# A change to a kernel

A Trainium2 kernel in raw Bass. Each change is traced through the code before it is run; then its result is given, and at the end why.

## The inputs

From the reference program:

~~~python
kernel_name = 'mk_cond_resid_d2_seqx_r2_36115d'
_drawn_inputs = setup_inputs
def setup_inputs(seed: int=0):
    np.random.seed(seed)
    _w = jnp.asarray
    def _rec_inputs():
        import jax
        import jax.numpy as jnp
        _rk = jax.random.key(seed)
        x = -7.109e-05 + 0.9999 * jax.random.normal(jax.random.fold_in(_rk, 1), (32, 128, 1024), jnp.float32)
        _lenS = 128 - jax.random.randint(jax.random.fold_in(_rk, 7), (32,), 0, max(1, 128 // 4) + 1, jnp.int32)
        _lenS2 = 128 - jax.random.randint(jax.random.fold_in(_rk, 8), (32,), 0, max(1, 128 // 4) + 1, jnp.int32)
        itok_B_1_198 = jax.random.randint(jax.random.fold_in(_rk, 11), (32,), 1, 199, jnp.int32)
        cond_1 = jax.random.uniform(jax.random.fold_in(_rk, 12), (32, 1), jnp.float32, 0.0, 1.37214)
        return (x, itok_B_1_198, cond_1)
    x, itok_B_1_198, cond_1 = _rec_inputs()
    def _L0_cond_setup():
        import jax, jax.numpy as jnp
        import numpy as np
        B, C, T = (128, 128, 1024)
        S, D = (200, 128)
        key = jax.random.key(seed)
        k1, k2, k3 = jax.random.split(key, 3)
        x = jax.random.normal(k1, (B, C, T), dtype=jnp.float32)
        conditions = jax.random.randint(k2, (B,), 0, S, dtype=jnp.int64)
        weights = jax.random.normal(k3, (S, C, D), dtype=jnp.float32) / jnp.sqrt(jnp.float32(C))
        return {'x': x, 'conditions': conditions, 'weights': weights}
    _L0_cond_all = _L0_cond_setup()
    _L0_cond_in = {k: v for k, v in _L0_cond_all.items() if k in ('weights',)}
    del _L0_cond_all
    def _L1_cond_setup():
        import jax, jax.numpy as jnp
        import numpy as np
        B, S, D_MODEL, NHEAD = (4, 1024, 1024, 16)
        HEAD_DIM = D_MODEL // NHEAD
        key = jax.random.key(seed)
        ks = jax.random.split(key, 6)
        scale = 1.0 / np.sqrt(D_MODEL)
        return {'hidden_states': jax.random.normal(ks[0], (B, S, D_MODEL), dtype=jnp.float32), 'attention_precision': jax.random.uniform(ks[1], (B, 1, 1), dtype=jnp.float32, minval=0.5, maxval=2.0), 'Wq': jax.random.normal(ks[2], (D_MODEL, D_MODEL), dtype=jnp.float32) * scale, 'Wk': jax.random.normal(ks[3], (D_MODEL, D_MODEL), dtype=jnp.float32) * scale, 'Wv': jax.random.normal(ks[4], (D_MODEL, D_MODEL), dtype=jnp.float32) * scale, 'Wo': jax.random.normal(ks[5], (D_MODEL, D_MODEL), dtype=jnp.float32) * scale}
    _L1_cond_all = _L1_cond_setup()
    _L1_cond_in = {k: v for k, v in _L1_cond_all.items() if k in ('Wq', 'Wk', 'Wv', 'Wo')}
    del _L1_cond_all
    return {'x': x, 'itok_B_1_198': itok_B_1_198, 'cond_1': cond_1, 'L0_cond_weights': _L0_cond_in['weights'], 'L1_cond_Wq': _L1_cond_in['Wq'], 'L1_cond_Wk': _L1_cond_in['Wk'], 'L1_cond_Wv': _L1_cond_in['Wv'], 'L1_cond_Wo': _L1_cond_in['Wo']}
def setup_inputs(seed=0):
    import zlib
    import numpy as np
    out = dict(_drawn_inputs(seed))
    spreads = {}
    factors = {}
    for name, (base, spread) in spreads.items():
        noise = np.random.default_rng([zlib.crc32(name.encode()), seed]).standard_normal(out[name].shape)
        drawn = base * np.exp(spread * noise) if base else spread * noise
        out[name] = jnp.asarray(drawn.astype(out[name].dtype))
    for name, factor in factors.items():
        out[name] = (out[name] * factor).astype(out[name].dtype)
    return out
~~~

## The kernel

This version passes the check below. Parts that the changes do not touch are left out, as marked.

~~~python
from contextlib import ExitStack
import numpy as np
import concourse.bass as bass
from concourse import mybir
B, S, D, H, HD = 32, 128, 1024, 16, 64
GB = 4
NG = B // GB
T = GB * S
DC = D // 128
NC = 4
NW = 200
NEG = -3.0e38
# ... lines 13 to 29 left out
    def put(self, t, item):
        self.due.setdefault(round(t * TICK), []).append(item)
    def __call__(self, tick):
        return self.due.get(tick, ())
def cond_attention(nc, x, idx, cond, w0, wq, wk, wv, wo, mask_d, ident_d, out):
# ... lines 35 to 46 left out
    with ExitStack() as ctx:
# ... lines 48 to 55 left out
        beta = sb("beta", [128, B])
# ... lines 57 to 149 left out
        SC2 = ctx.enter_context(nc.psum_tensor("p_SC", [128, 2, 512], f32))
# ... lines 151 to 155 left out
        pe_sc, pe_pv = sem("scores"), sem("values")
# ... lines 157 to 173 left out
        dve_s, dve_m, act_e, dve_r = sem("masked"), sem("row_max"), sem("exp"), sem("row_recip")
# ... lines 175 to 202 left out
        step_at, sc_at, pv_at = At(), At(), At()
# ... lines 204 to 209 left out
        order, bank_of, before = [], {}, {}
# ... lines 211 to 251 left out
                l0_x1.put(q + 0.75, (bb, h))
                if turned_by_dve(bb):
                    l0_turn.put(p + (10.5, 14)[h], (bb, h))
                    l0_move.put(p + (11.5, 15)[h], (bb, h))
                    x_high.put(p + 17.5 + 0.75 * h, (bb, h))
                    x_low.put(p + 18.5 + 0.75 * h, (bb, h))
                else:
                    l0_b.put(q + 5, (bb, h))
                    l0_X.put(q + (6.5, 5.75)[h], (bb, h))
                    l0_XL.put(q + (8.25, 6.75)[h], (bb, h))
        l0_wi.put(-8, 0)
        l0_wh.put(-6.5, 0)
        l0_wl.put(-6, 0)
        for h in range(2):
            l0_xh.put(-10 + h, (0, h))
            l0_xl.put(-9.5 + h, (0, h))
            l0_a.put(-5.5 + h, (0, h))
            l0_x1.put(-4 + h, (0, h))
            l0_b.put(-3 + h, (0, h))
            l0_X.put(-2 + 0.75 * h, (0, h))
            l0_XL.put(-1.5 + h, (0, h))
        for b in range(1, GB):
            plan_l0(b, 8 * b - 9)
        for p in range(2, NP):
            t = T_SEV + PAIR * (p - 2)
            plan_l0_pair(2 * p, t - 30)
            plan_l0_pair(2 * p + 1, t - 16)
        T_load, T_add, T_high, T_low = At(), At(), At(), At()
        Z_add, S_high, S_low, r_at, g_at, P_at = (At() for _ in range(6))
        for c in range(4):
            T_load.put((10, 13, 30, 39)[c], c)
            for i in range(4):
                t = (24, 33, 42, 51)[c] + i
                T_add.put(t, (c, i))
                T_high.put(t + 1, (c, i))
                T_low.put(t + 2, (c, i))
        for p in range(2, NP):
            t = T_SEV + PAIR * (p - 2)
            X_store.put(t - 4, p)
            for i in range(4):
                Z_add.put(t + (-4.5, -3, -1.25, 0.25)[i], (p, i))
                S_high.put(t + (-1.25, 6, 9.5, 13.5)[i], (p, i))
                S_low.put(t + (-0.25, 7, 10.5, 14.5)[i], (p, i))
            for i in range(7):
                for d in range(4):
                    P_at.put(t + 4 * i + d, (p, i, d))
            r_at.put(t + 4.25, p)
            for i, d in enumerate((8, 16, 20, 24, 28)):
                g_at.put(t + d + 0.25, (p, i))
            for i, d in enumerate((12, 21, 25, 29)):
                n = 2 * GB + 4 * (p - 2) + i
                if i == 0:
                    v_ev.put(t + d + 0.25, n)
                v_store.put(t + d + 1.25, n)
        for p in range(2):
            X_store.put((27, 48)[p], p)
        def quiet(cell):
            return T_ATT + 16 * cell + 21 + 9.5
        p_load, p_split, W_load = At(), At(), At()
        for m in range(16):
            t = T_SEV + PAIR * (2 + m // 2) + (10.5, 23.25)[m % 2]
            p_load.put(t - 9, m)
            p_split.put(t, m)
        for m in range(16, 32):
            p_load.put(quiet(1) - 22 + 11 * (m - 16) if m < 18 else quiet(m - 16) + 2.5, m)
            p_split.put(quiet(m - 14), m)
        for t, item in ((-19.75, (0, 0)), (-11.75, (1, 0)), (-10.5, (0, 1)), (-4, (1, 1)), (3, (0, 2)), (10, (1, 2))):
            W_load.put(T_ATT + t, item)
        for j in range(NGRP):
            t0 = T_ATT + STEPS * j
            for c in range(NC):
                n = 4 * j + c
                for i, kind in enumerate("qk"):
                    block(kind, n)
                    for d in range(DC):
                        step_at.put(t0 + 16 * c + 8 * i + d, (kind, n, d))
                done = t0 + 16 * c + 8
                late = 2.5 if n else 0
                q_ev.put(done + late, n)
                ql_ev.put(done + late + 1, n)
                done += 8
                kh_ev.put(done + 0.25, n)
                kl_ev.put(done + 1, n)
# ... lines 335 to 341 stand in the diff
                for k in range(2):
                    P = 2 * n + k
                    recip_at.put(a + 4 + 2 * k, P)
                    norm_at.put(a + 4.25 + 2 * k, P)
                    turn_at.put(a + 7.5 + 1.5 * k, P)
                    last = n == 4 * NGRP - 1
                    half_at.put(a + (20 if last else 25.25) + 0.5 * k, P)
                    ptl_at.put(a + (20.75 if last else 26) + 1.5 * k, P)
                    v = a + (27.25 + 3.25 * k if last else 29 + 4.5 * k)
                    own = v + (1.75 if n >= 4 * NGRP - 2 else (1.75, 8.5)[k])
                    for z in range(2):
                        pv_at.put(v, 2 * P + z)
                    other_at.put(v + 0.75, P)
                    own_at.put(own, P)
                    at_at.put(own + 1.25, P)
            if j and j != NG:
                for i in range(8):
                    X_load.put(t0 - STEPS + ((25.5, 41.5)[i // 4] if j in (1, NG + 1) else (9.5, 25.5, 41.5)[i // 3]), (j, i))
            for k in range(2):
                V_load.put(t0 + ((-11, 2.75)[k] if j == 0 else -38.5 + 16 * k if j == NG else -6.5), (j, k))
            for u in range(GB):
                v_split.put(t0 + ((17, 19, 27.75, 28.75)[u] if j == 0 else 3.75 + u + 14 * (u // 2)), (j, u))
        t = T_ATT + STEPS * (NG - 1)
        for d, item in ((41.5, (2, 1)), (41.5, (2, 0)), (57.5, (3, 1)), (57.5, (2, 2)), (73.5, (3, 2)), (73.5, (3, 0))):
            W_load.put(t + d, item)
        W1_load = At()
        for n in range(2):
            W1_load.put(t + 9.5 + 16 * n, n)
        for b in range(GB):
            t = T_END + (-70.5, -54.5, -38.5, -22.5)[b]
            y_load.put(t, b)
            y_high.put(t + (11.75 if b == 0 else 10), b)
            y_low.put(t + 12.75, b)
        turns = [(b, half) for half in (1, 0) for b in range(GB)]
        x1_load = At()
        for o in range(N_OUT):
            x1_load.put(T_END + ((-4, -4, 8, 10)[o] if o < 4 else 8 * o - 20), o)
        O_PLACE = (0, 1, 2, 3, 0, 1, 3, 2)
        O_load, O_add, O_split, O_fetch = At(), At(), At(), At()
        def O_cell(m):
            return quiet(18 + m if m < 10 else 26 + m)
        for c in range(4):
            for place, k in ((0, 6), (1, 5), (3, 7), (2, 7)):
                O_load.put(O_cell(8 * (c - 1) + k) + 2 if c else quiet(17) + 3, (c, place))
            for k in range(8):
                O_split.put(O_cell(8 * c + k), (c, k))
                if k >= 4:
                    O_add.put(O_cell(8 * c + k) - 6, (c, k))
        for k, high, low in ((3, -38.5, -54.5), (1, -22.5, -22.5), (0, -6.5, -6.5), (5, 8, 8), (2, 9.5, 9.5),
                             (6, 26.5, 26.5), (4, 38.5, 38.5), (7, 46, 46)):
            O_fetch.put(T_END + high, (k, 0))
            O_fetch.put(T_END + low, (k, 1))
        yp_load, xp_load, S_add, A_high, A_low, R_at, f_at, c_at, x_at, o_store = (At() for _ in range(10))
        for q in range(NPAIR):
            t = T_PAIR + PAIR * q
            early = t - PAIR
            yp_load.put(T_END + (24, 24.25)[q] if q < 2 else t - PAIR - 8, q)
            xp_load.put(t + 5 if q == 0 else t - PAIR + 8, q)
            for i in range(4):
                S_add.put(early + (1, 3, 7, 12)[i], (q, i))
            for i in range(7):
                A_high.put(early + (1, 2, 3, 5.5, 6.5, 10, 15)[i], (q, i))
                A_low.put(early + (2, 3, 4, 6.5, 7.5, 11, 16.5)[i], (q, i))
                R_at.put(t + 4 * i, (q, i))
            f_at.put(t + 4.25, q)
            for i, d in enumerate((8, 12, 16, 20, 24, 28)):
                c_at.put(t + d + 0.25, (q, i))
                if i in (1, 3, 4, 5):
                    o_store.put(t + d + 1, (q, i))
            for i, d in enumerate((11, 13, 17.5) if q == 0 else (5, 10, 17.5)):
                x_at.put(t + d, (q, i))
        for o in range(N_OUT):
            block("o", o)
        def four(tile):
            return tile.rearrange("p (k s) -> p k s", k=4)
        def x_slot(bb):
            return 3 if bb == 3 else bb % 3
        def x_tile(bb):
            if bb == 3:
                return XR[:, 0:4, :].rearrange("p d s -> p (d s)")
# ... lines 422 to 601 left out
        def three(bank, lh, ll, rh, rl, first, last, goes_on=False):
# ... lines 603 to 675 left out
        def pe_scores(U):
# ... lines 677 to 687 left out
            mm.then_inc(pe_sc, 1)
# ... lines 689 to 769 left out
        def pe_program():
            pe_zeros(18)
            for tick in range(T_START * TICK, (T_OUT + 4) * TICK):
# ... lines 773 to 787 left out
                for U in sc_at(tick):
# ... lines 789 to 850 left out
        def act_program():
            for tick in range(T_START * TICK, (T_OUT + 4) * TICK):
# ... lines 853 to 904 left out
                for n in kh_ev(tick):
                    act.wait_ge(pe_k, n + 1)
                    if n:
                        act.wait_ge(pe_sc, 4 * n)
# ... lines 909 to 911 left out
                for n in q_ev(tick):
                    act.wait_ge(pe_q, n + 1)
                    if n:
                        act.wait_ge(pe_sc, 4 * n)
# ... lines 916 to 1013 left out
            elif i == 1:
                dve.tensor_tensor(GA[:, 2, :], bank, GA[:, 0, :], ALU.add).then_inc(dve_g, 1)
            else:
                n = 2 * GB + 4 * k + i - 1
                if i == 2:
                    dve.wait_ge(dve_g, 5 * k + 2)
                dve.wait_ge(s_V[n % 4], 16 * (n // 4))
                dve.tensor_tensor(v_slot(n), bank, GA[:, (2, 0, 1)[i - 2], :], ALU.add).then_inc(dve_g, 1)
        def dve_program():
            dve.wait_ge(l_ix, 16)
            dve.tensor_scalar(ix2[:], ix[:], 0, NW, ALU.is_lt, ALU.mult).then_inc(dve_ix, 1)
            dve.wait_ge(dve_ix, 1)
            dve.tensor_tensor(ix[:], ix[:], ix2[:], ALU.add).then_inc(dve_ix, 1)
            dve.wait_ge(dve_ix, 2)
            dve.tensor_scalar(ix2[:], ix[:], 0, NW - 1, ALU.max, ALU.min).then_inc(dve_ix, 1)
            for tick in range(T_START * TICK, (T_OUT + 4) * TICK):
                if tick == 8 * TICK:
                    dve.wait_ge(l_cond, 16)
                    dve.tensor_scalar(beta[:], beta[:], 4.0, HD ** -0.5, ALU.min, ALU.mult).then_inc(dve_beta, 1)
                for bb, h in l0_xl(tick):
                    if bb >= GB:
                        continue
                    dve.wait_ge(act_xh, 2 * bb + h + 1)
                    dve.tensor_tensor(xl[h][:], x_tile(bb)[:, h * 512:(h + 1) * 512], xh[h][:].bitcast(f32), ALU.subtract).then_inc(dve_xl, 1)
                for p, i in g_at(tick):
                    dve_gather(p, i)
                for bb, h in l0_XL(tick):
                    dve_X_half(bb, h)
                for bb, h in l0_turn(tick):
                    dve.wait_ge(act_x1, 2 * bb + 2)
                    n = half_turns(bb, h)
                    if n == 1:
                        dve.wait_ge(dve_TL, 16)
                    else:
                        wait_moved(dve, bb if h else max(k for k in range(bb) if turned_by_dve(k)), 1 - h)
                    half = x_tile(bb).rearrange("p (c j e) -> p j c e", j=4, e=32)[:, 2 * h:2 * h + 2]
                    dve.transpose(TT[:], half).then_inc(dve_tt, 1)
                for bb, h in l0_move(tick):
                    dve.wait_ge(dve_tt, half_turns(bb, h))
                    if h == 0:
                        wait_x_free(dve, bb)
                    for i, j in moves(bb, h, dve):
                        dve.tensor_copy(move_to(bb, i, j), move_from(i, j)).then_inc(dve_XR, 1)
                for bb, h in x_low(tick):
                    p, b = divmod(bb, 2)
                    dve.wait_ge(act_X, 2 * bb + h + 1)
                    chunks = slice(h * 4, h * 4 + 4)
                    dve.tensor_tensor(x_place(XLP, bb, chunks), raw_x(p, b, h), x_place(XHP, bb, chunks).bitcast(f32), ALU.subtract).then_inc(dve_X, 1)
                for p, i in S_low(tick):
                    s = S_ORDER[i]
                    dve.wait_ge(act_S, 4 * (p - 2) + i + 1)
                    dve.tensor_tensor(four(SL[:, s, :]), x_sum(s), four(SH[:, s, :]).bitcast(f32), ALU.subtract).then_inc(dve_S, 1)
                for wi in w_low(tick):
                    high, low = wv_tile(wi)
                    dve.wait_ge(act_w, wi + 1)
                    dve.tensor_tensor(low, W0[wi // 8][:, wi % 8, :], high.bitcast(f32), ALU.subtract).then_inc(dve_w, 1)
                for c, i in T_add(tick):
                    left, right = ((1, 0), (3, 1), (3, 0), (2, 3))[i]
                    raw = raw_wv(c)
                    if i:
                        dve.wait_ge(dve_T, 4 * c + i)
                    else:
                        dve.wait_ge(l_T[c % 2], 64 * (c // 2 + 1))
                    dve.tensor_tensor(raw[T_PLACE[i]], raw[left], raw[right], ALU.subtract).then_inc(dve_T, 1)
                for c, i in T_low(tick):
                    dve.wait_ge(act_T, 4 * c + i + 1)
                    high, low = WSH[T_SLOT[i]][:, c, :], WSL[T_SLOT[i]][:, c, :]
                    dve.tensor_tensor(low, raw_wv(c)[T_PLACE[i]], high.bitcast(f32), ALU.subtract).then_inc(dve_TL, 1)
                for m in p_split(tick - TICK):
                    raw, high, low = qk_piece(m)
                    dve.wait_ge(act_p, m + 1)
                    dve.tensor_tensor(low, raw, high.bitcast(f32), ALU.subtract).then_inc(dve_p, 1)
                for n in kl_ev(tick):
                    dve.wait_ge(act_k, n + 1)
                    dve.tensor_tensor(KL[:], PJ[bank_of["k", n]][:], KH[:].bitcast(f32), ALU.subtract).then_inc(dve_k, 1)
                for n in ql_ev(tick):
                    dve.wait_ge(act_q, n + 1)
                    dve.tensor_tensor(QL[:], PJ[bank_of["q", n]][:], QH[:].bitcast(f32), ALU.subtract).then_inc(dve_q, 1)
                for U in mask_at(tick):
                    n, u = divmod(U, GB)
# ... lines 1094 to 1100 stand in the diff
                    dve.scalar_tensor_tensor(
                        out=PP[:, u], in0=SC2[:, :, 128 * u:128 * u + 128], scalar=beta[:, bb:bb + 1],
                        in1=mask[:].unsqueeze(1).to_broadcast([128, 2, 128]), op0=ALU.mult, op1=ALU.add).then_inc(dve_s, 1)
                for U in mask_at(tick):
                    u = U % GB
                    dve.wait_ge(dve_s, U + 1)
                    dve.tensor_reduce(st[:, 0, u, :], PP[:, u], AX, ALU.max, negate=True).then_inc(dve_m, 1)
                for P in recip_at(tick):
                    u = 2 * (P % 2)
                    dve.wait_ge(act_e, 4 * P + 4)
                    dve.reciprocal(st[:, 2, u:u + 2, :], st[:, 1, u:u + 2, :]).then_inc(dve_r, 1)
                for P in turn_at(tick):
                    dve_turn(P)
                for P in own_at(tick):
                    k = P % 2
                    dve.wait_ge(act_c, 2 * P + 2)
                    if P >= 2 * (4 * NGRP - 1):
                        dve.wait_ge(pe_sc, GB * 64)
                    elif P >= 2:
                        dve.wait_ge(s_at[k], 16 * (P // 2))
                    for h in range(2):
                        r = slice(64 * h, 64 * h + 64)
                        both = PV2[r, :, 256 * h:256 * h + 256].rearrange("p u (a q) -> p u q a", a=2)
                        dve.tensor_reduce(at_tile(P)[r], both, AX, ALU.add).then_inc(dve_M, 1)
                for c, k in O_split(tick - TICK):
                    m = 8 * c + k
                    dve.wait_ge(act_O, m + 1)
                    if m:
                        dve.wait_ge(dve_O, m)
                    dve.tensor_tensor(OL[:], wo_rows(O_PLACE[k]), OH[:].bitcast(f32), ALU.subtract).then_inc(dve_O, 1)
                for q, i in A_low(tick):
                    dve.wait_ge(act_A, 7 * q + i + 1)
                    ah, al = operand(q, i)
                    dve.tensor_tensor(al, raw_operand(q, i), ah.bitcast(f32), ALU.subtract).then_inc(dve_A, 1)
                for q, i in c_at(tick):
                    dve.wait_ge(pe_R, 7 * q + i + 2)
                    bank = p_bank(q, i + 1)[:]
                    if i == 0:
                        dve.wait_ge(act_f, q + 1)
                        if q:
                            dve.wait_ge(pool_x, 3 * q)
                        else:
                            dve.wait_ge(s_at[1], 16 * 64)
                        dve.tensor_tensor(LATE[:, 1, :], bank, LATE[:, 0, :], ALU.add).then_inc(dve_c, 1)
                    elif i == 2:
                        if q == 0:
                            dve.wait_ge(s_out[2], 32)
                        dve.tensor_tensor(LATE[:, 2, :], bank, LATE[:, 0, :], ALU.add).then_inc(dve_c, 1)
                    else:
                        b, half = {1: (0, 0), 3: (1, 1), 4: (1, 0), 5: (0, 1)}[i]
                        if i == 1:
                            dve.wait_ge(l_xp[q % 2], 32 * (q // 2 + 1))
                        else:
                            dve.wait_ge(pool_x, 3 * q + {3: 3, 4: 1, 5: 2}[i])
                        dve.tensor_tensor(x1_half(q, b, half), bank, x1_half(q, b, half), ALU.add).then_inc(dve_c, 1)
                if T_END * TICK <= tick < T_PAIR * TICK and tick % (DC * TICK) == DC * TICK - 1:
                    o = (tick - T_END * TICK) // (DC * TICK)
                    dve.wait_ge(pe_o, o + 1)
                    dve.wait_ge(l_x1[o % 4], 16 * (o // 4 + 1))
                    dve.tensor_tensor(out_tile(o), PJ[bank_of["o", o]][:], out_tile(o), ALU.add).then_inc(dve_out, 1)
        def pool_x_sum(p, i):
            k = p - 2
            a11, a12, a21, a22 = raw_x(p, 0, 0), raw_x(p, 0, 1), raw_x(p, 1, 0), raw_x(p, 1, 1)
            if i == 0:
                wait_moved(pool, 2 * p + 1, 1)
                if k:
                    pool.wait_ge(dve_S, 4 * (k - 1) + 3)
                else:
                    pool.wait_ge(dve_TL, 16)
                pool.tensor_tensor(x_sum(0), a21, a22, ALU.add).then_inc(pool_Z, 1)
            elif i == 1:
                pool.wait_ge(pool_Z, 4 * k + 1)
                pool.tensor_tensor(x_sum(1), x_sum(0), a11, ALU.subtract).then_inc(pool_Z, 1)
            elif i == 2:
                pool.wait_ge(pool_Z, 4 * k + 2)
                if turned_by_dve(2 * p + 1):
                    pool.wait_ge(dve_X, 4 * p + 3)
                pool.tensor_tensor(x_sum(2), a11, a21, ALU.subtract).then_inc(pool_Z, 1)
            else:
                if k:
# ... lines 1181 to 1366 left out
        def sp_load_x1(o):
            b, half = turns[o]
            if o < 4:
# ... lines 1370 to 1372 left out
                if o >= 2:
                    sp.wait_ge(pe_sc, GB * 64)
# ... lines 1375 to 1426 left out
        def sp_load_pair(q):
# ... lines 1428 to 1434 left out
            done = NG + 2 + q // 2
            sp_wait_at(done)
# ... lines 1437 to 1566 left out
~~~

## The check

Each version is built for the chip and then run in the instruction-level simulator with its race detector on. The run must end, and the outputs must be finite and agree with the reference within bounds. A version can fail by a data race, a semaphore race, a deadlock, NaN or inf, wrong values, a read of memory that it has not written, or a refusal by the build. The simulator fills memory that was never written with NaN and refuses most reads of bytes that still belong to an earlier tile. The race detector takes semaphore waits and drains, with what follows from them, as order. Queue order serves between TensorE's matmuls and transposes, except in the row-tile case below; on another engine it does not order a compute instruction's write after an earlier compute instruction's read, whatever the distance. It also counts as data races, when nothing orders them, two engines on one PSUM bank and 32-partition quadrant, reads included; two matmuls from different row tiles of one tiling mode into one bank and quadrant; and two Pool instructions in which different Q7 cores both read or both write the same 16 partitions, the cores being counted from each operand's start partition. A wait on an engine's compute instruction covers its earlier compute instructions. Most reads of SBUF or PSUM bytes last written under another tensor's name are refused, padding included.

## Change 1, to the kernel above

~~~diff
--- before.py
+++ after.py
@@ -335,7 +335,7 @@
                 a = done + 5
                 for u in range(GB):
                     k = u // 2
-                    sc_at.put(a, GB * n + u)
+                    sc_at.put(a + k, GB * n + u)
                     mask_at.put(a + 1 + 2 * k, GB * n + u)
                     exp_at.put(a + (2, 3, 4, 5)[u], GB * n + u)
                 move_at.put(a + 10, n)
@@ -1094,7 +1094,7 @@
                     bb = GROUP[n // NC] * GB + u
                     if n and u == 0:
                         dve.wait_ge(dve_t, 2 * n)
-                    dve.wait_ge(pe_sc, GB * n + GB)
+                    dve.wait_ge(pe_sc, GB * n + 2 * (u // 2) + 2)
                     if U == 0:
                         dve.wait_ge(l_mask, 16)
                         dve.wait_ge(dve_beta, 1)
~~~

### Trace

1. Hunk 1 moves the scores of u = 2, 3 from tick a to tick a + 1 in PE's program (`sc_at`, consumed by `pe_scores`, destination `SC2`, semaphore `pe_sc`). Hunk 2 lowers DVE's wait on `pe_sc` before the masking read of `SC2` from 4n + 4 to 4n + 2 for u = 0, 1, and leaves 4n + 4 for u = 2, 3. No shape, tile, operand or increment changes.

2. Schedule, first cell. With j = 0, c = 0, n = 0, `done` becomes T_ATT + 16 and a = T_ATT + 21. Scores U = 0, 1 sit at a and U = 2, 3 now at a + 1. `mask_at` has U = 0, 1 at a + 1 and U = 2, 3 at a + 3. Middle cell n = 5: U = 20, 21 at a, 22, 23 at a + 1. Last cell n = 63: U = 252, 253, then 254, 255. Every put still occurs, in rising U, so `pe_sc` counts 1 to 256 as before.

3. Can the late scores lock the queues? `kh_ev` and `q_ev` of cell n + 1 wait `pe_sc` >= 4(n + 1). The next cell's first such event, `q_ev`, is at 16 + 8 + 2.5 ticks from t0 for n + 1 = 1; the moved scores are at 16 + 6. They precede in plan order the event that needs them, and the K event comes later still. DVE's first mask for n needs only the scores at a. From these lines no cycle appears. The waits inside `pe_scores` are partly left out.

4. Do the lowered counts cover the data? U = 4n: 4n + 2 + 0; U = 4n + 1: the same; U = 4n + 2 and 4n + 3: 4n + 4. For n = 5 that is 22, 22, 24, 24. Each `mm.then_inc(pe_sc, 1)` is on a matmul, and matmuls complete in order, so a value of 22 means U = 20 and 21 are landed. The bytes DVE reads are therefore complete, and the read of never-written or stale values is excluded by count.

5. Which banks does the read touch? `SC2` is `[128, 2, 512]` fp32. One index of the middle dim is 512 × 4 = 2048 bytes, one bank. The mask reads `SC2[:, :, 128 * u:128 * u + 128]`: columns 0 to 127 of both banks for u = 0, 128 to 255 for u = 1, 256 to 383 and 384 to 511 for u = 2, 3. So the four u are column slices of the same two banks, across all four quadrants. The scores of u = 2, 3 must be written to columns 256 to 511 of those same two banks, since the mask reads them there.

6. Is DVE's read of u = 0, 1 ordered with PE's write of u = 2, 3? Formerly the wait for 4n + 4 put every write of the cell ahead of the first read. Now, at n = 0, DVE passes at `pe_sc` = 2, then the mask and beta waits, and issues `scalar_tensor_tensor` on columns 0 to 127 of both banks, then 128 to 255. PE at a + 1 issues U = 2, 3 into columns 256 to 511. DVE does not wait for these. The reverse edge would need a PE wait that covers DVE's first two masks, such as one on `dve_s` >= 4n + 2, before U = 4n + 2; the change adds none, and the printed tail of `pe_scores` shows only the increment. In the old order all four scores shared tick a ahead of the masks, and the first masks waited for all of them, so such a wait would have deadlocked the passing code. This excludes a hidden edge in the unchanged function.

7. Does distance in columns help? The Trainium skill's PSUM page says TensorE writing and VectorE reading one bank and 32-partition quadrant collide even at disjoint columns. The check counts this pair as a data race. The tick plan only sets queue positions; it is not an order between engines.

8. Accumulation bits: a fresh group at u = 2 may clear bits in the bank, but the u = 0, 1 groups are complete by PE order, and clearing leaves data. This does not change the numbers.

9. The second half: masks U = 4n + 2, 4n + 3 wait for 4n + 4, when no score of the cell remains. The next cell's first score needs the older reads finished, by waits untouched here. The same overlap as in step 6 repeats in all 64 cells.

10. Weighing: counts cover the data and no cycle is visible, but DVE reads two banks while PE may write them, with no order either way. The forecast is a PSUM bank conflict reported by the race detector, most likely at the first cell.

Verdict before the run: it fails with a data race (chance of passing: 3 in 100).

### Result

The version failed with a data race.

~~~text
PsumBankConflict: PSUM bank conflict (core 0): DVE READ(p_SC) and the earlier PE WRITE(p_SC) both use PSUM bank 3, partitions 0-31, and nothing orders them: the earlier instruction is PE instruction #1831 and engine DVE is only synchronized with PE instructions through #1817.
Prior Instruction I-14526 :  PE Matmult out=[dt.float32@p_SC_set+384:[[1024, 128], [1, 128]]] in=[dt.float32r@t_KH_set+384:[[512, 64], [1, 128]], dt.float32r@t_QL_set+384:[[512, 64], [1, 128]]] start_tensor_calc=False stop_tensor_calc=True tile_size=(64, 128) tile_position=(0, 0) 
Current Instruction I-5302 : DVE TensorScalarPtr wait:S[beta]>=1 out=[dt.float32@t_PP_set:[[1024, 128], [1, 256]]] in=[dt.float32@p_SC_set:[[1024, 128], [512, 2], [1, 128]], dt.float32@t_beta_set+28:[[32, 128], [1, 1]], dt.float32@t_mask_set:[[128, 128], [0, 2], [1, 128]]] op0=AluOpType.mult reverse0=False op1=AluOpType.add reverse1=False apply_transpose=False is_tensor_scalar_addr=False is_scalar_tensor_tensor=True is_tensor_tensor_scan=False negate_second_output=False  update:S[masked]++1
~~~

## Trying a fix

Steps 5 to 7 found this fault. PE instruction #1831, writing `p_SC_set+384`, is the u = 3 score; the DVE read at `p_SC_set` is mask u = 0. DVE knows PE only through #1817, yet both use bank 3. PE must wait for `dve_s` before U = 4n + 2.

~~~diff
--- before.py
+++ after.py
@@ -336,5 +336,5 @@
                 for u in range(GB):
                     k = u // 2
-                    sc_at.put(a + k, GB * n + u)
+                    sc_at.put(a + 2 * k, GB * n + u)
                     mask_at.put(a + 1 + 2 * k, GB * n + u)
                     exp_at.put(a + (2, 3, 4, 5)[u], GB * n + u)
@@ -675,4 +675,6 @@
                 mm.then_inc(pe_P, 1)
         def pe_scores(U):
+            if U % GB == 2:
+                nc.tensor.wait_ge(dve_s, U)
             n, u = divmod(U, GB)
             cols = slice(u * 128, (u + 1) * 128)
~~~

At U = 4n + 2 the wait for `dve_s` >= U covers both first masks; the second masks still wait for 4n + 4, so PE and DVE alternate on the banks. Scores at a + 2 follow masks at a + 1 and precede `q_ev` at a + 5.5, so the printed plan shows no cycle. The remaining risk is a left-out wait that turns this edge into a deadlock, which seems unlikely. Chance of passing: 87 in 100.

The patched version passed the check.

The run confirms that the `dve_s` wait cures the race and does not deadlock; the patched version was not run on a chip. Both lowered counts stay. Given up is any overlap of the second pair of scores with the first pair of masks, which the shared banks forbid. The move from `a + k` to `a + 2 * k` was not tested apart from the wait, so its need is not proven.

## Why change 1 failed

The rule is the Trainium skill's, on its PSUM page: TensorE and VectorE collide on one PSUM bank and 32-partition quadrant even at disjoint columns. Before the change, the wait for `GB * n + GB` protected these lines, since the first mask of a cell followed all four scores.

A chip is at risk too: that page reports a collision error (status 1004) and reads that mostly return wrong data when the accesses overlap in time.

The trace in hindsight. The forecast was right, for the right cause; steps 5 to 7 decided it. Step 6 rested partly on left-out lines of `pe_scores`; its argument that a PE wait on `dve_s` there would have deadlocked the old kernel holds, since DVE's first mask waited for 4n + 4. With that count lowered, the patched version carries such a wait and ends. Whether the split schedule without it is free of deadlock (step 3) stays open, because the failing run stopped at the race.

To carry over. When a wait on a PE count is lowered so that a reader can start on part of a PSUM tile, check whether the writes still outstanding fall in the same bank and quadrant and, if they do, whether a wait orders them after the read; complete data in the columns read is not enough.
